# A change to a kernel

A Trainium2 kernel in raw Bass. Each change is traced through the code before it is run; then its result is given, and at the end why.

## The inputs

From the reference program:

~~~python
kernel_name = 'mk_macaron_d1_jaxref_r8_01b902'
~~~

The reference program's inputs, by name, type and shape:

~~~text
L0_attn_x: float32 [1, 1024, 256]
L0_attn_ln1_g: float32 [256]
L0_attn_ln1_b: float32 [256]
L0_attn_ln2_g: float32 [256]
L0_attn_ln2_b: float32 [256]
L0_attn_tm_g: float32 [256]
L0_attn_tm_b: float32 [256]
L0_attn_time_decay: float32 [256]
L0_attn_time_first: float32 [256]
L0_attn_Wk: float32 [256, 256]
L0_attn_Wv: float32 [256, 256]
L0_attn_Wr: float32 [256, 256]
L0_attn_Wo: float32 [256, 256]
L0_attn_bo: float32 [256]
L0_attn_cm_g: float32 [256]
L0_attn_cm_b: float32 [256]
L0_attn_Wck: float32 [256, 1024]
L0_attn_Wcv: float32 [1024, 256]
L0_attn_Wcr: float32 [256, 256]
L0_ffn_norm1_w: float32 [256]
L0_ffn_norm2_w: float32 [256]
L0_ffn_wq: float32 [256, 2048]
L0_ffn_wk: float32 [256, 512]
L0_ffn_wv: float32 [256, 512]
L0_ffn_wo: float32 [2048, 256]
L0_ffn_gate_w: float32 [256, 8]
L0_ffn_w1: float32 [8, 256, 512]
L0_ffn_w3: float32 [8, 256, 512]
L0_ffn_w2: float32 [8, 512, 256]
~~~

## The kernel

This version passes the check below. Parts that the changes do not touch are left out, as marked.

~~~python
from contextlib import ExitStack
import numpy as np
import concourse.bass as bass
from concourse import mybir
F32 = mybir.dt.float32
F32R = mybir.dt.float32r
BF16 = mybir.dt.bfloat16
F16 = mybir.dt.float16
I32 = mybir.dt.int32
U32 = mybir.dt.uint32
ALU = mybir.AluOpType
ACT = mybir.ActivationFunctionType
AX = mybir.AxisListType
P = 128
T, D = 1024, 256
NT, DC = T // P, D // P
HEADS, KVH, HD = 16, 4, 128
REP = HEADS // KVH
E, F = 8, 512
# ... lines 20 to 23 left out
IC = RI // P
HALF = 512
SCALE = float(1.0 / np.sqrt(HD))
EPS, EPS_RWKV = 1e-5, 1e-12
# ... lines 28 to 30 left out
ROUND = 12582912.0
RES = 0
# ... lines 33 to 38 stand in the diff
def scores_us(w):
    return 3 * sum(max(0.111, 0.006 + 0.00044 * (hi - lo)) for lo, hi in scores_at(w // P - 1)[1])
def group_order(more, opening=False, carry=False):
    steps = {}
    def add(engine, step, us, place, *before):
# ... lines 44 to 91 left out
        before = [(what, *blocks[n - 1][:2]) for what in ("project", "crossed", "straight", "rotated")] if n else [None] * 4
# ... lines 93 to 100 left out
    if opening:
        for t in range(4, NT):
            place = t - 2.5 if t == NT - 1 else 0.1 + 0.25 * (t - 4)
# ... lines 104 to 115 left out
    for step, before in later:
# ... lines 117 to 122 left out
        for step, (engine, us, at, before) in steps.items():
# ... lines 124 to 136 left out
        engine, us, _, _ = steps[step]
# ... lines 138 to 142 left out
EARLY = 2
# ... lines 144 to 155 left out
    found, n, last = {}, 0, [None, None]
# ... lines 157 to 162 left out
_first = [("k", 0)] + [("q0", k) for k in range(REP)]
# ... lines 164 to 166 left out
def opening():
    pe, act, dve, pool = [], [], [], []
    blocks, early = len(_first), len(_first) + REP
    for n in range(blocks):
# ... lines 171 to 186 stand in the diff
        pool += [("times_sines", *_first[n])] if n < blocks else []
        pool += [("qk_low", *_first[n - 2])] if 0 <= n - 2 < blocks and on_pool(n - 2) else []
    return {"PE": pe, "ACT": act, "DVE": dve, "Pool": pool}
FIRST = opening()
# ... lines 191 to 199 left out
def constants():
# ... lines 201 to 203 left out
    rope = np.concatenate([np.concatenate([cos, cos]), np.concatenate([-sin, sin])], axis=1)
    ident = np.eye(P, dtype=np.float32)
    r = np.arange(P)
    mask = np.where(r[None, :] <= r[:, None], 0.0, -BIG).astype(np.float32)
    before = (r[:, None] < r[None, :]).astype(np.float32) / P
# ... lines 209 to 225 left out
def macaron(nc, a, out, scratch):
    rows_dram, y_dram, xsave_dram = scratch
    with ExitStack() as ctx:
        def sb(name, shape, dt=F32, c=ctx):
            return c.enter_context(nc.sbuf_tensor(name, shape, dt))
        def sem(name):
            return ctx.enter_context(nc.semaphore(name))
        ps = ctx.enter_context(nc.psum_tensor("ps", [P, 8, 512], F32))
        h = sb("h", [P, NT, D])
        rope = sb("rope", [P, 2, T])
# ... lines 236 to 256 left out
        probs = sb("probs", [P, 2, REP, T])
# ... lines 258 to 262 left out
        ident = square[:, 0, :]
# ... lines 264 to 269 left out
        cols = sb("cols", [P, 2, 8])
        gate = sb("gate", [P, DC, E])
        place16 = sb("place16", [P, P], F16)
        stats = sb("stats", [P, NT, 6])
        meanvar = sb("meanvar", [P, NT, 2])
        mean = sb("mean", [P, NT])
        var = sb("var", [P, 2, NT])
        std = sb("std", [P, 2, NT])
        rstd = sb("rstd", [P, 2, NT])
# ... lines 279 to 281 left out
        with ExitStack() as phase:
            tokT = sb("tokT", [P, 2, DC, T], F32R, c=phase)
# ... lines 284 to 287 left out
            crossed = sb("crossed", [P, 2, HALF], c=phase)
            probsT = sb("probsT", [P, 3, 2, REP * P], F32R, c=phase)
            attnT = sb("attnT", [P, 2, 2, REP * P], F32R, c=phase)
            w_in = sb("w_in", [P, DC, REP * HD + HD], c=phase)
            with ExitStack() as routing_phase:
# ... lines 293 to 302 stand in the diff
            w1 = experts[:, :, 0:DC * F].rearrange("p e (c n) -> p e c n", c=DC)
            w3 = experts[:, :, DC * F:2 * DC * F].rearrange("p e (c n) -> p e c n", c=DC)
# ... lines 305 to 330 left out
            xT_low = sb("xT_low", [P, DC, 1 + T], F32R, c=phase)
# ... lines 332 to 335 left out
        with ExitStack() as phase:
# ... lines 337 to 347 left out
            kT_high = sb("kT_high", [P, IC, HALF], F32R, c=phase)
            kT_low = sb("kT_low", [P, IC, HALF], F32R, c=phase)
            xT_high = sb("xT_high", [P, DC, 1 + T], F32R, c=phase)
            rg = sb("rg", [P, NT // 2, 2 * D], c=phase)
            decT = sb("decT", [P, NT, D], c=phase)
            sb("values_in_place", [P, 1016], c=phase)
            Wvg = sb("Wvg", [P, DC, D], c=phase)
# ... lines 355 to 367 stand in the diff
            "tokT_high scores_ready max_ready exp_done rowinv_ready pool_step "
            "turn_done probsT_high probsT_low pv_done attnT_high attnT_low squared out_ps out_added "
            "logits_ps routing_ps pick_ready gap_ready gap_exp in_tile marked sources_ps token_ready row_ready "
            "rows_ready rows_stored base_ready x_sum hT_done hT_out rstd_ready gate_ready "
            "xs_turned xsT_high xsT_ready up_done silu_done hid_ready hid_turned hidT_ready down_done ys_ready "
# ... lines 373 to 379 stand in the diff
        added = [sem("added_even"), sem("added_odd")]
        expert_in = [sem(f"expert_in_{e}") for e in range(E)]
        pair_in = [sem(f"pair_in_{n}") for n in range(NT // 2)]
        PAR = [(NS + 1) // 2, NS // 2]
        x_dram = a["L0_attn_x"].rearrange("a (t p) d -> p (a t) d", p=P)
        out_dram = out.rearrange("a (t p) d -> p (a t) d", p=P)
        xsave = xsave_dram.rearrange("(t p) d -> p t d", p=P)
# ... lines 387 to 394 left out
        def column(name):
            return a[name].rearrange("(c p) -> p c", p=P)
        def softmax_n(gg, i, hd):
            if gg % KVH == 0 and i < EARLY:
                return gg * SOFT + (hd * EARLY + i if hd < REP else EARLY * REP)
# ... lines 400 to 406 stand in the diff
                self.users, self.last = slot_users(order)
                self.first = first = order is FIRST
                self.qk0 = 10 * KVH * f + (0 if first else len(_first) + 10 * g + (1 if g else 0))
                self.qk = {}
                for step in order["PE"]:
                    if step[0] == "project":
                        self.qk[step[1:]] = len(self.qk)
            def slot(self, step):
                return self.users[step][0]
            def v_bank(self, t):
                return V_BANK[t] if t < len(V_BANK) else 2 * self.slot(("v", t, 0))
# ... lines 418 to 424 stand in the diff
                return self.qk0 + self.qk[block]
        def out_bank(i, k, order):
            return 6 + (i + k) % 2 if i == NT - 1 and order is ORDERS[False] else 6 + i % 2
        def qk_place(what, k):
            if what in ("k", "kk"):
                return REP * HD, k, keysT[:, :, k * HALF:(k + 1) * HALF]
            half = int(what[1])
            return k * HD, half, queriesT[:, :, k, half * HALF:(half + 1) * HALF]
        block = ctx.enter_context(nc.Block())
# ... lines 434 to 445 stand in the diff
            def load_expert(e):
                sp.dma_start(w1[:, e], a["L0_ffn_w1"][e].rearrange("(c p) n -> p c n", p=P)).then_inc(expert_in[e], 16)
                sp.dma_start(w3[:, e], a["L0_ffn_w3"][e].rearrange("(c p) n -> p c n", p=P)).then_inc(expert_in[e], 16)
                sp.dma_start(w2[:, e], a["L0_ffn_w2"][e].rearrange("(c p) n -> p c n", p=P)).then_inc(expert_in[e], 16)
            def attention_weights(f):
                def load(g, first=False):
                    gg = f * KVH + g
                    sp.dma_start(w_in[:, :, 0:REP * HD], wq_d[:, :, bass.ds(g, 1), :]).then_inc(S["qkv_in"], 16)
# ... lines 454 to 459 stand in the diff
                        load_constants()
                    sp.dma_start(wo_in[:], wo_d[:, bass.ds(g, 1), :, :]).then_inc(S["wo_in"], 16)
                if f == 0:
                    load(0, True)
# ... lines 464 to 471 stand in the diff
                    load(g)
            def mixing_weights():
                for n, name in enumerate(("ln1_g", "ln1_b", "ln2_g", "ln2_b", "bo", "time_decay")):
# ... lines 475 to 489 left out
            def moe(f):
                sp.wait_ge(S["projected_qk"], 10 * KVH * (f + 1))
                load_expert(0)
                sp.wait_ge(S["scores_ready"], SOFT * KVH * (f + 1))
                for e in (1, 5, 6, 7):
                    load_expert(e)
                sp.wait_ge(S["pv_done"], NT * KVH * (f + 1))
# ... lines 497 to 500 left out
                sp.dma_start(x, x_dram if f == 0 else xsave).then_inc(S["x_back"], 16)
# ... lines 502 to 506 left out
                for n in range(NT // 2):
                    pair = slice(2 * n, 2 * n + 2)
                    sp.dma_start(x[:, pair, :], y_choices[0, :, pair, :]).then_inc(pair_in[n], 16)
                    sp.dma_start(second[:, pair, :], y_choices[1, :, pair, :]).then_inc(pair_in[n], 16)
            attention_weights(0)
# ... lines 512 to 517 stand in the diff
                sp.dma_start(out_dram[:, 2 * n:2 * n + 2, :], x[:, 2 * n:2 * n + 2, :]).then_inc(S["stored"], 16)
            sp.wait_ge(S["stored"], 16 * (NT // 2))
        @block.gpsimd
        def _(pool):
            def split(g_n, dst, src, arrived, need, signal):
                pool.wait_ge(S[arrived], need * (g_n + 1))
                one = ones[:, 0:1].rearrange("p (a b) -> p a b", a=1).broadcast_to([P, src.shape[1], src.shape[2]])
                pool.tensor_tensor(dst[:, 0], src, one, ALU.mult).then_inc(S[signal], 1)
                pool.wait_ge(S[signal], 2 * g_n + 1)
                pool.tensor_tensor(dst[:, 1], src, dst[:, 0].bitcast(F32), ALU.subtract).then_inc(S[signal], 1)
            def group(f, g, order):
                grp = Group(f, g, order)
                for what, i, k in order["Pool"]:
                    if what == "wo_split":
                        continue
                    if what == "w_split":
                        pool.wait_ge(S["projected_qk"], grp.qk_n(("q1", REP - 1)) + 1)
                        split(grp.gg + 1, w_qkv, w_in[:], "qkv_in", 32, "w_split")
                        continue
                    _, half, dst = qk_place(i, k)
                    n, (direct, across) = grp.qk_n((i, k)), grp.terms((i, k))
                    if what == "qk_low":
                        pool.wait_ge(S["qk_high"], len(_first) * f + grp.qk[i, k] + 1)
                        if grp.qk[i, k] or f:
                            pool.wait_ge(S["qk_ready"], n)
                        pool.tensor_tensor(dst[:, 1], direct, dst[:, 0].bitcast(F32), ALU.subtract
                                           ).then_inc(S["qk_ready"], 1)
                        continue
                    pool.wait_ge(S["cross_ready"], n + 1)
                    if what == "times_sines":
                        pool.tensor_tensor(across, across, rope[:, 1, half * HALF:(half + 1) * HALF], ALU.mult
                                           ).then_inc(S["sines_in"], 1)
                        continue
                    r = n - len(_first) * (f + 1)
                    pool.tensor_tensor(across, across, rope[:, 1, half * HALF:(half + 1) * HALF], ALU.mult
                                       ).then_inc(S["rotated"], 1)
                    pool.wait_ge(S["rotated"], 3 * r + 1)
                    pool.wait_ge(S["straight_ready"], n + 1)
                    pool.tensor_tensor(dst[:, 0], direct, across, ALU.add).then_inc(S["rotated"], 1)
                    pool.wait_ge(S["rotated"], 3 * r + 2)
                    pool.tensor_tensor(direct, direct, across, ALU.add).then_inc(S["rotated"], 1)
                    pool.wait_ge(S["rotated"], 3 * r + 3)
                    pool.tensor_tensor(dst[:, 1], direct, dst[:, 0].bitcast(F32), ALU.subtract).then_inc(S["qk_ready"], 1)
                if order is SECOND or order is ORDERS[True]:
                    if g:
                        pool.wait_ge(S["out_ps"], 2 * NT * grp.gg)
                    else:
                        pool.wait_ge(S["v_done_ps"], NT * (f + 1))
                    split(grp.gg + 1, w_o[(grp.gg + 1) % 2], wo_in[:], "wo_in", 16, "wo_split")
            def first_weights(f):
                pool.wait_ge(S["w_split"], 2 * KVH * f + 1)
                pool.tensor_tensor(w_qkv[:, 1], w_in[:], w_qkv[:, 0].bitcast(F32), ALU.subtract).then_inc(S["w_split"], 1)
            def value_weights(f):
                pool.wait_ge(S["wv_high"], f + 1)
                pool.tensor_tensor(w_v[:, 1], wv_in[:], w_v[:, 0].bitcast(F32), ALU.subtract).then_inc(S["wv_low"], 1)
# ... lines 573 to 586 stand in the diff
                group(f, KVH - 1, ORDERS[False])
# ... lines 588 to 600 left out
            def moe(f):
# ... lines 602 to 610 left out
                        scatter(f, tau - 1)
# ... lines 612 to 620 stand in the diff
            attention(1)
            moe(1)
        @block.scalar
        def _(act):
            n_std = [0]
            def sqrt(k=1):
                n_std[0] += 1
                act.wait_ge(S["var_ready"], n_std[0])
                act.activation(std[:, 0:k, :], var[:, 0:k, :], ACT.Sqrt).then_inc(S["std_ready"], 1)
            def group(f, g, order):
                grp = Group(f, g, order)
                gg = grp.gg
                for what, i, k in order["ACT"]:
                    if what == "crossed":
                        n, (_, across), s = grp.qk_n((i, k)), grp.terms((i, k)), grp.slot(("project", i, k))
                        scale = SCALE if i in ("k", "kk") else 1.0
# ... lines 637 to 642 stand in the diff
                        act.activation(across[64:128, :], ps[0:64, 2 * s, :], ACT.Copy, scale=scale
                                       ).then_inc(S["cross_ready"], 1)
                    if what == "qk_high":
# ... lines 646 to 651 stand in the diff
                    if what == "exp":
# ... lines 653 to 658 stand in the diff
                                       bias=negmax[:, m:m + 1], scale=-1.0, accum_out=rowsum[:, r:r + 1]).then_inc(S["exp_done"], 1)
                    if what == "high":
                        m = turns_before(i) + k
                        act.wait_ge(S["turn_done"], TURNS * gg + m + 1)
                        act.activation(probsT[:, m % 3, 0, :], ps[:, 4 + m % 2, :], ACT.Copy).then_inc(S["probsT_high"], 1)
                    if what == "attn_high":
                        act.wait_ge(S["pv_done"], NT * gg + i + 1)
                        act.activation(attnT[:, i % 2, 0, :], ps[:, 6 + i % 2, :], ACT.Copy).then_inc(S["attnT_high"], 1)
                    if what == "hT_out":
                        act.wait_ge(S["hT_done"], NT * f + i + 1)
                        act.activation(hT[:, i].rearrange("p c n -> p (c n)"), ps[:, i % 3, 0:D], ACT.Copy
                                       ).then_inc(S["hT_out"], 1)
            def first_weights(f):
                act.wait_ge(S["qkv_in"], 32 * (KVH * f + 1))
                act.activation(w_qkv[:, 0], w_in[:], ACT.Copy).then_inc(S["w_split"], 1)
# ... lines 674 to 693 stand in the diff
                    group(f, g, ORDERS[True])
                group(f, KVH - 1, ORDERS[False])
            def split_up(f, tau, k, e):
# ... lines 697 to 699 left out
                block = slice(k * DC * F, (k + 1) * DC * F)
                act.activation(parts13[:, par, 0, block], experts[:, bass.ds(e, 1), block], ACT.Copy
# ... lines 702 to 707 stand in the diff
                                   scale=cols[:, c, N2:N2 + 1]).then_inc(S["xsT_high"], 1)
# ... lines 709 to 712 left out
            def take_hid(f, tau):
                act.wait_ge(S["hid_turned"], NS * f + tau + 1)
                act.activation(hidT[:, tau % 2, :], ps[:, 6, :], ACT.Copy).then_inc(S["hidT_ready"], 1)
            def take_ys(f, tau):
# ... lines 717 to 720 left out
                act.activation(ys[:, par, :], ps[:, 7, 0:D], ACT.Copy).then_inc(S["ys_ready"], 1)
# ... lines 722 to 725 left out
            def moe(f):
                sqrt()
                act.wait_ge(S["rstd_ready"], f + 1)
                for t in range(NT):
                    act.activation(rows_out[:, t, :], h[:, t, :], ACT.Copy, scale=rstd[:, 0, t:t + 1]).then_inc(S["rows_ready"], 1)
# ... lines 731 to 784 left out
            def deviations(level, half, k=1):
                n_std[0] += 1
                cols4 = slice(4 * half, 4 * half + 4)
# ... lines 788 to 804 left out
            def take(half):
                act.wait_ge(S["z_turned"], 1 + half)
                for c in range(DC):
                    act.activation(xT[:, c, 1 + half * HALF:1 + (half + 1) * HALF], ps[:, 4 + 2 * half + c, :], ACT.Identity,
                                   scale=cols[:, c, TMG:TMG + 1], bias=cols[:, c, TMB:TMB + 1]).then_inc(S["xT_taken"], 1)
            def mix_shifted(half):
                place = slice(half * HALF, (half + 1) * HALF)
# ... lines 812 to 817 left out
            def high(half):
                for c in range(DC):
                    place = slice(1 + half * HALF, 1 + (half + 1) * HALF)
# ... lines 821 to 836 left out
            def receptance(n):
# ... lines 838 to 840 left out
                if n >= 4:
                    act.wait_ge(S["cv_used"], n - 3)
                act.activation(rg[:, n % 4, 0:D], ps[:, n % 4, 0:D], ACT.Sigmoid).then_inc(S["cr_sig"], 1)
            def rwkv():
                act.wait_ge(S["small_in"], 16 * 4)
                act.activation(cr_high[:], Wcr[:], ACT.Copy).then_inc(S["wk_high"], 1)
                act.wait_ge(S["xT_edge"], 1)
                act.activation(xT_high[:, :, 0:1], xT[:, :, 0:1], ACT.Copy).then_inc(S["xT_high"], 1)
# ... lines 849 to 883 left out
                first_weights(1)
# ... lines 885 to 898 stand in the diff
        def _(dve):
            steps = [0]
            def link(ins):
                steps[0] += 1
# ... lines 903 to 957 stand in the diff
                dve.wait_ge(S["out_added"], REP * NT * KVH * (f + 1))
            def group(f, g, order):
                grp = Group(f, g, order)
                gg = grp.gg
                for what, i, k in order["DVE"]:
                    if what == "straight":
# ... lines 964 to 966 left out
                        if order is FIRST and grp.qk[i, k] >= 4:
                            dve.wait_ge(S["qk_ready"], n - 3)
                        dve.scalar_tensor_tensor(out=direct, in0=ps[:, 2 * s, :],
                                                 scalar=SCALE if i in ("k", "kk") else 1.0,
                                                 in1=rope[:, 0, half * HALF:(half + 1) * HALF],
                                                 op0=ALU.mult, op1=ALU.mult).then_inc(S["straight_ready"], 1)
                    if what == "qk_sum":
                        n, (direct, across) = grp.qk_n((i, k)), grp.terms((i, k))
                        dve.wait_ge(S["sines_in"], len(_first) * f + grp.qk[i, k] + 1)
                        dve.wait_ge(S["straight_ready"], n + 1)
                        dve.tensor_tensor(direct, direct, across, ALU.add).then_inc(S["qk_sum"], 1)
                    if what == "qk_low":
                        n, (direct, _), (_, _, dst) = grp.qk_n((i, k)), grp.terms((i, k)), qk_place(i, k)
                        dve.wait_ge(S["qk_high"], len(_first) * f + grp.qk[i, k] + 1)
# ... lines 981 to 986 stand in the diff
                                          ).then_inc(S["v_low"], 1)
                    if what == "max":
                        s, w, m = 2 * grp.slot(("scores", i, k)), (i % NT + 1) * P, (i % 2) * REP + k
# ... lines 990 to 995 left out
                    if what == "low":
                        m = turns_before(i) + k
                        dve.wait_ge(S["probsT_high"], TURNS * gg + m + 1)
                        dve.tensor_tensor(probsT[:, m % 3, 1, :], ps[:, 4 + m % 2, :], probsT[:, m % 3, 0, :].bitcast(F32),
                                          ALU.subtract).then_inc(S["probsT_low"], 1)
                    if what == "attn_low":
                        m = (i % 4) * REP
                        dve.wait_ge(S["attnT_high"], NT * gg + i + 1)
                        dve.tensor_tensor(attnT[:, i % 2, 1, :], ps[:, 6 + i % 2, :], attnT[:, i % 2, 0, :].bitcast(F32),
                                          ALU.subtract).then_inc(S["attnT_low"], 1)
                        dve.reciprocal(rowinv[:, m:m + REP], rowsum[:, m:m + REP]).then_inc(S["rowinv_ready"], 1)
                    if what == "added":
# ... lines 1008 to 1010 left out
                        for hd in (2 * k, 2 * k + 1):
                            if hd:
                                dve.wait_ge(S["out_added"], REP * (NT * gg + i) + hd)
                            dve.scalar_tensor_tensor(out=h[:, i % NT, :], in0=ps[:, out_bank(i, k, order), (hd % 2) * D:(hd % 2 + 1) * D],
                                                     scalar=rowinv[:, m + hd:m + hd + 1], in1=h[:, i % NT, :],
                                                     op0=ALU.mult, op1=ALU.add).then_inc(S["out_added"], 1)
# ... lines 1017 to 1114 left out
                dve.tensor_scalar(var[:, 0, :], var[:, 1, :], EPS, None, ALU.add).then_inc(S["var_ready"], 1)
# ... lines 1116 to 1159 left out
            def spread(level, half):
                n_std[0] += 1
                cols4 = slice(4 * half, 4 * half + 4)
# ... lines 1163 to 1168 left out
            def invert(level, half, n, k=1):
                cols4 = slice(4 * half, 4 * half + 4)
                dve.wait_ge(S["std_ready"], n)
                link(dve.reciprocal(inverse_of[:, level, 0:k, cols4], deviation[:, level, 0:k, cols4]))
            def shift(level, half):
                cols4 = slice(4 * half, 4 * half + 4)
# ... lines 1175 to 1190 left out
            def mix(half):
                place, next_place = slice(half * HALF, (half + 1) * HALF), slice(1 + half * HALF, 1 + (half + 1) * HALF)
# ... lines 1193 to 1217 left out
            def low(half):
                place = slice(1 + half * HALF, 1 + (half + 1) * HALF)
# ... lines 1220 to 1232 left out
                        dve.tensor_tensor(relu[:, n % 4, :], relu[:, n % 4, :], relu[:, n % 4, :], ALU.mult).then_inc(S["ck_sq"], 1)
# ... lines 1234 to 1238 left out
            def gated_value(n):
                dve.wait_ge(S["cr_sig"], n + 1)
                dve.wait_ge(S["cv_done"], n + 1)
                link(dve.tensor_tensor(rg[:, n % 4, 0:D], rg[:, n % 4, 0:D], ps[:, 4 + n % 4, 0:D], ALU.mult))
                dve.tensor_tensor(x[:, n, :], x[:, n, :], rg[:, n % 4, 0:D], ALU.add).then_inc(S["cv_used"], 1)
                dve.wait_ge(S["cv_used"], n + 1)
                return dve.bn_stats(stats[:, n, :], x[:, n, :])
            def rwkv():
# ... lines 1247 to 1315 left out
                dve.wait_ge(S["dve_step"], step)
# ... lines 1317 to 1329 left out
                dve.wait_ge(S["dve_step"], step)
# ... lines 1331 to 1335 left out
                gated_value(0)
                gated_value(1)
                low(1)
# ... lines 1339 to 1350 stand in the diff
            attention(1)
# ... lines 1352 to 1371 stand in the diff
                    group(f, g, ORDERS[True])
                group(f, KVH - 1, ORDERS[False])
# ... lines 1374 to 1380 left out
            def group(f, g, order):
                grp = Group(f, g, order)
                gg = grp.gg
                every = slice(None)
                for step in order["PE"]:
                    what, i, k = step
                    if step in grp.users:
# ... lines 1388 to 1391 left out
                        if user is not None and user[0] == "scores":
                            pe.wait_ge(S["exp_done"], softmax_n(of.gg, user[1], user[2]) + 1)
                        elif user is not None and user[0] == "v":
# ... lines 1395 to 1404 stand in the diff
                            last = products(ps[:, grp.v_bank(i), :], parts(tokT, c, slice(i * P, (i + 1) * P)), parts(w_v, c),
                                            c == 0, c == DC - 1)
                        last.then_inc(S["v_done_ps"], 1)
                    if what == "project":
                        pe.wait_ge(S["w_split"], 2 * (gg + (1 if i in ("q1", "kk") or order is FIRST else 2)))
# ... lines 1410 to 1414 left out
                    if what == "scores":
                        if order is FIRST and i == 0:
                            pe.wait_ge(S["qk_ready"], 10 * gg + k + 2)
                        elif i % NT == 0 and k == 0 and order is not FIRST:
                            pe.wait_ge(S["qk_ready"], 10 * (gg + i // NT) + 5)
                        if i == 4:
                            pe.wait_ge(S["qk_ready"], 10 * gg + 6 + k + 1)
# ... lines 1422 to 1511 left out
            def down(f, tau):
# ... lines 1513 to 1518 left out
                for c in range(FC):
                    place = slice(2 * DC * F + c * D, 2 * DC * F + (c + 1) * D)
# ... lines 1521 to 1580 left out
            def squares_in(th):
                for ic in range(IC):
# ... lines 1583 to 1587 left out
                    for c in range(DC):
                        if ic == 0:
                            pe.wait_ge(S["xT_low"], 1 + DC * th + c + 1)
                        place, key_of = slice(th * HALF, (th + 1) * HALF), slice(ic * P, (ic + 1) * P)
# ... lines 1592 to 1594 left out
                for t in range(4):
                    n = th * 4 + t
                    pe.wait_ge(S["ck_relu"], th * IC + 4 + t + 1)
                    place = slice(1 + n * P, 1 + (n + 1) * P)
# ... lines 1599 to 1602 left out
            def value(n):
                pe.wait_ge(S["kT_ready"], IC * (n // 4 + 1))
                if n >= 4:
                    pe.wait_ge(S["cv_used"], n - 3)
                place = slice(n % 4 * P, (n % 4 + 1) * P)
                for ic in range(IC):
                    last = products(ps[:, 4 + n % 4, 0:D], [kT_high[:, ic, place], kT_low[:, ic, place]],
                                    [cv_high[:, ic], cv_low[:, ic]], ic == 0, ic == IC - 1)
                last.then_inc(S["cv_done"], 1)
            def rwkv():
# ... lines 1613 to 1641 left out
                value(0)
                value(1)
                value(2)
                pe.wait_ge(S["cr_sig"], 4)
# ... lines 1646 to 1653 stand in the diff
            attention(1)
            moe(1)
_INS = ["L0_attn_x", "L0_attn_ln1_g", "L0_attn_ln1_b", "L0_attn_ln2_g", "L0_attn_ln2_b", "L0_attn_tm_g",
        "L0_attn_tm_b", "L0_attn_time_decay", "L0_attn_time_first", "L0_attn_Wv", "L0_attn_Wr", "L0_attn_Wo",
# ... lines 1658 to 1667 left out
    for name, value in given.items():
# ... lines 1669 to 1678 left out
~~~

## The check

Each version is built for the chip and then run in the instruction-level simulator with its race detector on. The run must end, and the outputs must be finite and agree with the reference within bounds. A version can fail by a data race, a semaphore race, a deadlock, NaN or inf, wrong values, a read of memory that it has not written, or a refusal by the build. The simulator fills memory that was never written with NaN and refuses most reads of bytes that still belong to an earlier tile.

## Change 1, to the kernel above

~~~diff
--- before.py
+++ after.py
@@ -33,6 +33,7 @@
 TURNS = NT * (NT + 1) // 2
 SOFT = NT * REP
 SPINS = (9, 18, 15, 54, 40, 12)
+OPENING_SPINS = 20
 def turns_before(i):
     return i * (i + 1) // 2
 HOP = 0.24
@@ -171,16 +172,22 @@
         pe += [("project", *_first[n])]
         if n >= 2:
             pe += [("v", n - 2, 0)]
+    pe += [("late_turn", t, 0) for t in range(NT // 2, NT)]
     for k in range(REP):
         pe += [("scores", i, k) for i in range(EARLY)]
         pe += [("v", 3 + k, 0)] if k < REP - 1 else []
     for n in range(early):
         act += [("crossed", *_first[n])] if n < blocks else []
+        act += [("late_sqrt", 0, 0)] if n == 0 else []
         act += [("qk_high", *_first[n - 2])] if 0 <= n - 2 < blocks else []
+        act += [("late_y", t, 0) for t in (2 * n, 2 * n + 1)] if n in (2, 3) else []
+        act += [("late_high", c, 0) for c in range(DC)] if n == 4 else []
         act += [("exp", i, n - 4) for i in range(EARLY) if 0 <= n - 4 < REP]
         act += [("v_high", n - 5, 0)] if 0 <= n - 5 < 4 else []
         dve += [("straight", *_first[n])] if n < blocks else []
         dve += [("qk_sum", *_first[n - 1])] if 0 <= n - 1 < blocks else []
+        dve += [("late_h", 0, 0)] if n == 1 else []
+        dve += [("late_low", c, 0) for c in range(DC)] if n == 5 else []
         dve += [("qk_low", *_first[n - 2])] if 0 <= n - 2 < blocks and not on_pool(n - 2) else []
         dve += [("max", i, n - 4) for i in range(EARLY) if 0 <= n - 4 < REP]
         dve += [("v_low", n - 5, 0)] if 0 <= n - 5 < 4 else []
@@ -293,10 +300,11 @@
                 hT = sb("hT", [P, NT, DC, P], c=routing_phase)
             w_qkv = sb("w_qkv", [P, 2, DC, REP * HD + HD], F32R, c=phase)
             wo_in = sb("wo_in", [P, REP, D], c=phase)
-            w_o = [sb("w_o_even", [P, 2, REP, D], F32R, c=phase), None]
+            w_o = [None, None]
             with ExitStack() as opening_phase:
                 w_v = sb("w_v", [P, 2, DC, KVH * HD], F32R, c=opening_phase)
             w_o[1] = sb("w_o_odd", [P, 2, REP, D], F32R, c=phase)
+            w_o[0] = sb("w_o_even", [P, 2, REP, D], F32R, c=phase)
         wv_in = straight
         with ExitStack() as phase:
             experts = sb("experts", [P, E, 3 * DC * F], c=phase)
@@ -355,13 +363,14 @@
             bdW = sb("bdW", [P, DC, D], c=phase)
         relu = mixT[:].rearrange("p c (k n) -> p (c k) n", k=2)
         second = mixT[:].rearrange("p c (t d) -> p (c t) d", d=D)
-        crossed4 = probs[:, 0, :, EARLY * P:EARLY * P + HALF]
+        crossed4 = [crossed[:, 0, :], crossed[:, 1, :], probs[:, 0, 2, EARLY * P:EARLY * P + HALF],
+                    probs[:, 0, 0, EARLY * P:EARLY * P + HALF]]
         straight4 = probs[:, 1, :, EARLY * P:EARLY * P + HALF]
         N1, N2, TMG, TMB, CMG, CMB, TF, TD = range(8)
         OUTER, FIRST_NORM, INNER, LAST_NORM = range(4)
         S = {}
         for name in (
-            "square_in consts_in x_in x_in_last cols_in qkv_in wo_in saved x_back stored "
+            "square_in consts_in x_in x_in_last cols_in n1_in saved_late qkv_in wo_in saved x_back stored "
             "h_ready owner_ready dve_step consts_ready var_ready std_ready y_ready turned xT_ready "
             "w_split wo_split projected_qk v_done_ps wv_in wv_high wv_low cross_ready straight_ready rotated qk_ready v_high v_low "
             "sines_in qk_sum qk_high "
@@ -373,7 +382,7 @@
             "w13_high w13_low wts_ready weighted "
             "rows_in ck_in cv_in small_in wk_high wk_low xT_edge dec_done decsum_ps shift_ready h_normed z_ready z_turned "
             "xT_taken mix_half mix_ready m_done z_sum vs_ps vmix_ready u_done r_done r_ready r_used "
-            "xT_done xT_high xT_low ck_done ck_relu ck_sq kT_high kT_ready cr_done cr_sig cv_done cv_used x_final"
+            "xT_done xT_high xT_low ck_done ck_relu ck_sq kT_high kT_ready cr_done cr_sig cv_done cv_used"
         ).split():
             S[name] = sem(name)
         xs_in = [sem("xs_in_even"), sem("xs_in_odd")]
@@ -400,7 +409,6 @@
             return gg * SOFT + i * REP + hd
         ORDERS = {more: group_order(more, carry=True)[0] for more in (True, False)}
         SECOND = group_order(True, opening=True)[0]
-        TURN_OF = [0, 1]
         class Group:
             def __init__(self, f, g, order):
                 self.gg = f * KVH + g
@@ -418,7 +426,7 @@
             def terms(self, block):
                 n = self.qk[block]
                 if self.first:
-                    return straight4[:, n % 4, :], crossed4[:, n % 4, :]
+                    return straight4[:, n % 4, :], crossed4[n % 4]
                 r = self.qk0 - len(_first) * (self.gg // KVH + 1) + n
                 return straight[:, r % 2, :], crossed[:, r % 2, :]
             def qk_n(self, block):
@@ -434,12 +442,11 @@
         @block.sync
         def _(sp):
             sp.dma_start(x[:, 0:4, :], x_dram[:, 0:4, :]).then_inc(S["x_in"], 16)
-            sp.dma_start(x[:, 4:NT, :], x_dram[:, 4:NT, :]).then_inc(S["x_in_last"], 16)
             def load_constants():
-                for n, name in enumerate(("L0_ffn_norm1_w", "L0_ffn_norm2_w", "L0_attn_tm_g", "L0_attn_tm_b",
+                for n, name in enumerate(("L0_ffn_norm2_w", "L0_attn_tm_g", "L0_attn_tm_b",
                                           "L0_attn_cm_g", "L0_attn_cm_b", "L0_attn_time_first", "L0_attn_time_decay")):
                     with nc.allow_non_contiguous_dma(reason="256 single features"):
-                        sp.dma_start(cols[:, :, n], column(name)).then_inc(S["cols_in"], 16)
+                        sp.dma_start(cols[:, :, 1 + n], column(name)).then_inc(S["cols_in"], 16)
                 sp.dma_start(rope[:], a["c_rope"].rearrange("p (k t) -> p k t", k=2)).then_inc(S["consts_in"], 16)
                 sp.dma_start(small[:], a["c_small"]).then_inc(S["consts_in"], 16)
                 sp.dma_start(gate[:], chunks("L0_ffn_gate_w")).then_inc(S["consts_in"], 16)
@@ -454,6 +461,9 @@
                     sp.dma_start(w_in[:, :, REP * HD:], wk_d[:, :, bass.ds(g, 1), :]).then_inc(S["qkv_in"], 16)
                     if first:
                         sp.dma_start(square[:], a["c_square"].rearrange("p (k n) -> p k n", k=3)).then_inc(S["square_in"], 16)
+                        with nc.allow_non_contiguous_dma(reason="256 single features"):
+                            sp.dma_start(cols[:, :, N1], column("L0_ffn_norm1_w")).then_inc(S["n1_in"], 16)
+                        sp.dma_start(x[:, 4:NT, :], x_dram[:, 4:NT, :]).then_inc(S["x_in_last"], 16)
                     if g == 0:
                         sp.dma_start(wv_in[:], wv_d).then_inc(S["wv_in"], 16)
                     if first:
@@ -464,8 +474,10 @@
                 else:
                     sp.wait_ge(S["m_done"], 1)
                     load(0)
-                    sp.wait_ge(S["x_final"], 1)
-                    sp.dma_start(xsave, x).then_inc(S["saved"], 16)
+                    sp.wait_ge(S["cv_used"], NT // 2)
+                    sp.dma_start(xsave[:, 0:4, :], x[:, 0:4, :]).then_inc(S["saved"], 16)
+                    sp.wait_ge(S["cv_used"], NT)
+                    sp.dma_start(xsave[:, 4:NT, :], x[:, 4:NT, :]).then_inc(S["saved_late"], 16)
                 for g in range(1, KVH):
                     sp.wait_ge(S["w_split"], 2 * (f * KVH + g))
                     sp.wait_ge(S["wo_split"], 2 * (f * KVH + g))
@@ -512,6 +524,7 @@
             moe(0)
             attention_weights(1)
             sp.wait_ge(S["saved"], 16)
+            sp.wait_ge(S["saved_late"], 16)
             moe(1)
             for n in range(NT // 2):
                 sp.wait_ge(S["x_sum"], NT + 2 * n + 2)
@@ -573,14 +586,12 @@
             def attention(f):
                 if f == 0:
                     first_weights(f)
-                value_weights(f)
-                if f == 0:
+                    value_weights(f)
                     pool.wait_ge(S["consts_in"], 16 * 3)
                 group(f, 0, FIRST)
-                if f == 0:
-                    pool.wait_ge(S["qk_ready"], len(_first))
-                    pool.wait_ge(S["consts_ready"], 1)
-                    split(f * KVH, w_o[0], wo_in[:], "wo_in", 16, "wo_split")
+                pool.wait_ge(S["qk_ready"], 10 * KVH * f + len(_first))
+                pool.wait_ge(S["consts_ready"], 1)
+                split(f * KVH, w_o[0], wo_in[:], "wo_in", 16, "wo_split")
                 group(f, 0, SECOND)
                 for g in range(1, KVH - 1):
                     group(f, g, ORDERS[True])
@@ -612,9 +623,9 @@
                 scatter(f, NS - 1)
             def rwkv():
                 pool.wait_ge(S["kT_ready"], 2 * IC)
+                pool.wait_ge(S["h_ready"], NT + NT // 2)
                 first_weights(1)
-                pool.wait_ge(S["wo_split"], 2 * KVH + 1)
-                pool.tensor_tensor(w_o[0][:, 1], wo_in[:], w_o[0][:, 0].bitcast(F32), ALU.subtract).then_inc(S["wo_split"], 1)
+                value_weights(1)
             attention(0)
             moe(0)
             rwkv()
@@ -637,6 +648,10 @@
                         act.wait_ge(S["projected_qk"], n + 1)
                         if order is FIRST and grp.qk[i, k] >= 4:
                             act.wait_ge(S["qk_sum"], len(_first) * f + grp.qk[i, k] - 3)
+                        elif order is FIRST and grp.qk[i, k] == 3 and f:
+                            act.wait_ge(S["saved"], 16)
+                        elif order is SECOND and grp.qk[i, k] == 0:
+                            act.wait_ge(S["qk_ready"], n)
                         elif order is not FIRST:
                             act.wait_ge(S["qk_ready"], n - 1)
                         act.activation(across[0:64, :], ps[64:128, 2 * s, :], ACT.Copy, scale=scale)
@@ -646,6 +661,12 @@
                         (direct, _), (_, _, dst) = grp.terms((i, k)), qk_place(i, k)
                         act.wait_ge(S["qk_sum"], len(_first) * f + grp.qk[i, k] + 1)
                         act.activation(dst[:, 0], direct, ACT.Copy).then_inc(S["qk_high"], 1)
+                    if what == "late_sqrt":
+                        stream_sqrt(1)
+                    if what == "late_y":
+                        take_y(f, i)
+                    if what == "late_high":
+                        token_high(f, 1, i)
                     if what == "v_high":
                         act.wait_ge(S["v_done_ps"], NT * f + i + 1)
                         act.activation(values[:, 0, i, :], ps[:, grp.v_bank(i), :], ACT.Copy).then_inc(S["v_high"], 1)
@@ -653,6 +674,8 @@
                         n, w, slot_n = softmax_n(gg, i, k), (i % NT + 1) * P, grp.slot(("scores", i, k))
                         m, r = (i % 2) * REP + k, (i % 4) * REP + k
                         at, _ = scores_at(i % NT)
+                        if order is FIRST and f:
+                            act.wait_ge(S["saved_late"], 16)
                         act.wait_ge(S["max_ready"], n + 1)
                         act.activation(probs[:, i % 2, k, 0:w],
                                        ps[:, 2 * slot_n:2 * slot_n + 2, :].rearrange("p b n -> p (b n)")[:, at:at + w], ACT.Exp,
@@ -674,20 +697,26 @@
             def value_weights(f):
                 act.wait_ge(S["wv_in"], 16 * (f + 1))
                 act.activation(w_v[:, 0], wv_in[:], ACT.Copy).then_inc(S["wv_high"], 1)
+            def stream_sqrt(half):
+                n_std[0] += 1
+                cols4 = slice(4 * half, 4 * half + 4)
+                act.wait_ge(S["var_ready"], n_std[0])
+                act.activation(std[:, :, cols4], var[:, :, cols4], ACT.Sqrt).then_inc(S["std_ready"], 1)
+            def take_y(f, t):
+                act.wait_ge(S["h_ready"], NT * f + t + 1)
+                act.activation(y[:, t, :], h[:, t, :], ACT.Copy, scale=rstd[:, 1, t:t + 1]).then_inc(S["y_ready"], 1)
+            def token_high(f, half, c):
+                act.wait_ge(S["n1_in"], 16)
+                act.wait_ge(S["turned"], NT * f + 4 * half + 4)
+                act.activation(tokT[:, 0, c, half * HALF:(half + 1) * HALF], ps[:, 2 * c + half, :], ACT.Copy,
+                               scale=cols[:, c, N1:N1 + 1]).then_inc(S["tokT_high"], 1)
+            def stream_start(f):
+                for t in range(NT // 2):
+                    take_y(f, t)
+                for c in range(DC):
+                    token_high(f, 0, c)
+                value_weights(f)
             def attention(f):
-                for t in range(NT):
-                    act.wait_ge(S["h_ready"], NT * f + t + 1)
-                    act.activation(y[:, t, :], h[:, t, :], ACT.Copy, scale=rstd[:, 1, t:t + 1]).then_inc(S["y_ready"], 1)
-                if f == 0:
-                    act.wait_ge(S["cols_in"], 16 * 8)
-                for half in range(2):
-                    act.wait_ge(S["turned"], NT * TURN_OF[f] + 4 * half + 4)
-                    for c in range(DC):
-                        act.activation(tokT[:, 0, c, half * HALF:(half + 1) * HALF], ps[:, 4 + 2 * half + c, :], ACT.Copy,
-                                       scale=cols[:, c, N1:N1 + 1]).then_inc(S["tokT_high"], 1)
-                value_weights(f)
-                if f:
-                    act.wait_ge(S["saved"], 16)
                 group(f, 0, FIRST)
                 group(f, 0, SECOND)
                 for g in range(1, KVH - 1):
@@ -702,6 +731,8 @@
                                ).then_inc(S["w13_high"], 1)
             def take_xs(f, tau):
                 par = tau % 2
+                if tau == 0:
+                    act.wait_ge(S["cols_in"], 16 * 7)
                 act.wait_ge(S["xs_turned"], NS * f + tau + 1)
                 for c in range(DC):
                     act.activation(xsT[:, par, 0, c, :], ps[:, 4 + par, c * P:(c + 1) * P], ACT.Copy,
@@ -885,14 +916,14 @@
                 squares(1)
                 for n in range(4, NT):
                     receptance(n)
-                act.wait_ge(S["wo_in"], 16 * (KVH + 1))
-                act.activation(w_o[0][:, 0], wo_in[:], ACT.Copy).then_inc(S["wo_split"], 1)
+                stream_sqrt(0)
+                stream_start(1)
+            stream_sqrt(0)
             first_weights(0)
-            sqrt(2)
+            stream_start(0)
             attention(0)
             moe(0)
             rwkv()
-            sqrt(2)
             attention(1)
             moe(1)
         @block.vector
@@ -903,55 +934,60 @@
                 ins.then_inc(S["dve_step"], 1)
                 dve.wait_ge(S["dve_step"], steps[0])
             n_std = [0]
-            n_turn = [0]
-            def rstds(k=1):
+            late = [0]
+            def stream_norms(half):
                 n_std[0] += 1
-                dve.wait_ge(S["std_ready"], n_std[0])
-                link(dve.reciprocal(rstd[:, 0:k, :], std[:, 0:k, :]))
-            def aggregate():
-                for t in range(NT):
+                cols4 = slice(4 * half, 4 * half + 4)
+                for t in range(4 * half, 4 * half + 4):
                     last = dve.bn_aggr(meanvar[:, t, :], stats[:, t, :])
                 link(last)
-            def two_norms(eps1, eps2):
-                link(dve.tensor_scalar(var[:, 0, :], meanvar[:, :, 1], eps1, None, ALU.add))
-                link(dve.reciprocal(std[:, 0, :], var[:, 0, :]))
-                link(dve.tensor_tensor(var[:, 1, :], meanvar[:, :, 1], std[:, 0, :], ALU.mult))
-                dve.tensor_scalar(var[:, 1, :], var[:, 1, :], eps2, None, ALU.add).then_inc(S["var_ready"], 1)
-                rstds(2)
+                link(dve.tensor_scalar(var[:, 0, cols4], meanvar[:, cols4, 1], EPS, None, ALU.add))
+                link(dve.reciprocal(std[:, 0, cols4], var[:, 0, cols4]))
+                link(dve.tensor_tensor(var[:, 1, cols4], meanvar[:, cols4, 1], std[:, 0, cols4], ALU.mult))
+                dve.tensor_scalar(var[:, 1, cols4], var[:, 1, cols4], EPS, None, ALU.add).then_inc(S["var_ready"], 1)
+                return n_std[0]
+            def stream(half, n):
+                cols4 = slice(4 * half, 4 * half + 4)
+                dve.wait_ge(S["std_ready"], n)
+                link(dve.reciprocal(rstd[:, :, cols4], std[:, :, cols4]))
+                for t in range(4 * half, 4 * half + 4):
+                    dve.tensor_scalar(h[:, t, :], x[:, t, :], meanvar[:, t, 0:1], rstd[:, 0, t:t + 1],
+                                      ALU.subtract, ALU.mult).then_inc(S["h_ready"], 1)
+            def token_low(f, half, c):
+                place = slice(half * HALF, (half + 1) * HALF)
+                dve.wait_ge(S["n1_in"], 16)
+                dve.wait_ge(S["tokT_high"], 4 * f + 2 * half + c + 1)
+                dve.scalar_tensor_tensor(
+                    out=tokT[:, 1, c, place], in0=ps[:, 2 * c + half, :], scalar=cols[:, c, N1:N1 + 1],
+                    in1=tokT[:, 0, c, place].bitcast(F32), op0=ALU.mult, op1=ALU.subtract).then_inc(S["xT_ready"], 2)
             dve.memset(ones[:], 1.0)
             dve.memset(causal[:, 0:T - P], 0.0)
             link(dve.memset(ones16[:], 1.0 / P))
             def attention(f):
                 if f == 0:
-                    for t in range(NT):
-                        dve.wait_ge(S["x_in" if t < 4 else "x_in_last"], 16)
+                    dve.wait_ge(S["x_in"], 16)
+                    for t in range(NT // 2):
                         last = dve.bn_stats(stats[:, t, :], x[:, t, :])
                     link(last)
-                aggregate()
-                two_norms(EPS, EPS)
-                for t in range(NT):
-                    dve.tensor_scalar(h[:, t, :], x[:, t, :], meanvar[:, t, 0:1], rstd[:, 0, t:t + 1],
-                                      ALU.subtract, ALU.mult).then_inc(S["h_ready"], 1)
-                if f == 0:
+                    stream(0, stream_norms(0))
                     dve.wait_ge(S["square_in"], 16)
                     dve.tensor_copy(square16[:], square[:]).then_inc(S["consts_ready"], 1)
                     link(dve.tensor_copy(causal[:, T - P:T], square[:, 1, :]))
-                    dve.wait_ge(S["cols_in"], 16 * 8)
-                n_turn[0] += 1
-                for half in range(2):
-                    place = slice(half * HALF, (half + 1) * HALF)
+                    dve.wait_ge(S["x_in_last"], 16)
+                    for t in range(NT // 2, NT):
+                        last = dve.bn_stats(stats[:, t, :], x[:, t, :])
+                    link(last)
+                    late[0] = stream_norms(1)
                     for c in range(DC):
-                        dve.wait_ge(S["tokT_high"], 4 * f + 2 * half + c + 1)
-                        dve.scalar_tensor_tensor(
-                            out=tokT[:, 1, c, place], in0=ps[:, 4 + 2 * half + c, :], scalar=cols[:, c, N1:N1 + 1],
-                            in1=tokT[:, 0, c, place].bitcast(F32), op0=ALU.mult, op1=ALU.subtract).then_inc(S["xT_ready"], 2)
+                        token_low(f, 0, c)
+                group(f, 0, FIRST)
+                group(f, 0, SECOND)
                 if f == 0:
                     dve.wait_ge(S["consts_in"], 16 * 3)
+                    dve.wait_ge(S["cols_in"], 16 * 7)
                     for c in range(DC):
                         dve.tensor_scalar(gate[:, c, :], gate[:, c, :], cols[:, c, N2:N2 + 1], None, ALU.mult
                                           ).then_inc(S["gate_ready"], 1)
-                group(f, 0, FIRST)
-                group(f, 0, SECOND)
                 for g in range(1, KVH - 1):
                     group(f, g, ORDERS[True])
                 group(f, KVH - 1, ORDERS[False])
@@ -981,6 +1017,10 @@
                         dve.wait_ge(S["qk_ready"], n)
                         dve.tensor_tensor(dst[:, 1], direct, dst[:, 0].bitcast(F32), ALU.subtract
                                           ).then_inc(S["qk_ready"], 1)
+                    if what == "late_h":
+                        stream(1, late[0])
+                    if what == "late_low":
+                        token_low(f, 1, i)
                     if what == "v_low":
                         dve.wait_ge(S["v_high"], NT * f + i + 1)
                         dve.tensor_tensor(values[:, 1, i, :], ps[:, grp.v_bank(i), :], values[:, 0, i, :].bitcast(F32), ALU.subtract
@@ -1339,12 +1379,16 @@
                 gated_value(2)
                 add_h(2)
                 add_h(3)
-                gated_value(3)
+                link(gated_value(3))
                 squares(1)
-                for n in range(4, NT):
-                    last = gated_value(n)
-                link(last)
-                dve.sem_inc(S["x_final"], 1)
+                stream(0, stream_norms(0))
+                gated_value(4)
+                gated_value(5)
+                for c in range(DC):
+                    token_low(1, 0, c)
+                gated_value(6)
+                link(gated_value(7))
+                late[0] = stream_norms(1)
             attention(0)
             moe(0)
             rwkv()
@@ -1352,20 +1396,22 @@
             moe(1)
         @block.tensor
         def _(pe):
-            n_turn = [0]
-            pe.wait_ge(S["square_in"], 16)
             def spin(n, bank=4):
                 for _ in range(n):
                     pe.matmul(ps[:, bank, :], ones16[:], ones16x4, start=True, stop=True)
+            def turn_tokens(f, t):
+                pe.wait_ge(S["y_ready"], NT * f + t + 1)
+                for c in range(DC):
+                    last = pe.transpose(ps[:, 2 * c + t // 4, (t % 4) * P:(t % 4 + 1) * P], y[:, t, c * P:(c + 1) * P], ident)
+                last.then_inc(S["turned"], 1)
             def attention(f):
-                for t in range(NT):
-                    pe.wait_ge(S["y_ready"], NT * n_turn[0] + t + 1)
-                    for c in range(DC):
-                        last = pe.transpose(ps[:, 4 + 2 * (t // 4) + c, (t % 4) * P:(t % 4 + 1) * P], y[:, t, c * P:(c + 1) * P],
-                                            ident)
-                    last.then_inc(S["turned"], 1)
-                pe.wait_ge(S["xT_ready"], NT * n_turn[0] + 4)
-                n_turn[0] += 1
+                if f == 0:
+                    pe.wait_ge(S["dve_step"], 1)
+                    spin(OPENING_SPINS)
+                    pe.wait_ge(S["square_in"], 16)
+                    for t in range(NT // 2):
+                        turn_tokens(f, t)
+                pe.wait_ge(S["xT_ready"], NT * f + 4)
                 group(f, 0, FIRST)
                 group(f, 0, SECOND)
                 for g in range(1, KVH - 1):
@@ -1395,10 +1441,15 @@
                             pe.wait_ge(S["v_low"], NT * f + user[1] + 1)
                         elif user is not None:
                             pe.wait_ge(S["straight_ready"], of.qk_n(user[1:]) + 1)
+                    if what == "late_turn":
+                        turn_tokens(f, i)
                     if what == "v":
                         if i == 0:
                             pe.wait_ge(S["wv_low"], f + 1)
-                            pe.wait_ge(S["xT_ready"], NT * n_turn[0])
+                            if f:
+                                pe.wait_ge(S["cv_used"], NT)
+                        if i == 4:
+                            pe.wait_ge(S["xT_ready"], NT * (f + 1))
                         if i == 6:
                             pe.wait_ge(S["v_low"], NT * f + 3)
                         for c in range(DC):
@@ -1646,8 +1697,13 @@
                 last_half(1)
                 value(3)
                 squares_in(1)
-                for n in range(4, NT):
-                    value(n)
+                value(4)
+                value(5)
+                pe.wait_ge(S["cr_sig"], NT)
+                for t in range(NT // 2):
+                    turn_tokens(1, t)
+                value(6)
+                value(7)
             attention(0)
             moe(0)
             rwkv()
~~~

### Trace

1. The diff, hunk by hunk.
 - `OPENING_SPINS = 20` is added.
 - `opening()`: FIRST gains `late_turn` (PE), `late_sqrt`, `late_y`, `late_high` (ACT), `late_h`, `late_low` (DVE).
 - Allocation: `w_o_even` moves behind `w_v`/`w_o_odd`.
 - `crossed4` becomes a list: two halves of `crossed`, then `probs[:, 0, 2]` and `probs[:, 0, 0]`.
 - Semaphores: `n1_in` and `saved_late` added, `x_final` removed.
 - SP: the second half of x loads later, N1 gets its own load, `cols_in` drops to 7 loads, and the x save is split in two.
 - Pool: `w_o[0]` is split inside attention for both f; `value_weights(1)` moves to rwkv.
 - ACT: `stream_sqrt`, `take_y`, `token_high`, `stream_start`; waits on `saved` and `cols_in` are moved, and one on `saved_late` is added.
 - DVE: half-wise norms; the waits on `consts_in` and `cols_in` move to after `group(f, 0, SECOND)`.
 - rwkv end: token work is interleaved with values 4 to 7.
 - PE: `turn_tokens` uses banks `2 * c + t // 4`; spins come ahead of `square_in`.

2. Does FIRST deadlock? The `q0` blocks and the `qk_ready` count `10 * gg + k + 2` give five blocks. PE runs the projects and v0 to v2, then late turns 4 to 7, then scores. The late turns need `y_ready` 5 to 8 from ACT n=2 and 3. These need `h_ready` from DVE n=1, which needs `std_ready` from ACT n=0. ACT n=4 `late_high` waits `turned` 8, and DVE n=5 `late_low` follows it. DVE n=4 `max` needs scores, which PE issues after the late turns. No step waits on a later one in this chain. v4 waits `xT_ready` 8, reached by four increments of 2.

3. Do the late turns collide in PSUM? Half 0 uses banks 0 and 2, half 1 banks 1 and 3. Project 0 waits `xT_ready` `NT * f + 4`, so both readers of banks 0 and 2 are finished. Projects use even banks `2 * s`. Scores for i=0 and 1 are 128 and 256 columns wide; their offset and `V_BANK` are left out. If the early scores begin at the bank's start, banks 1 and 3 stay free until `late_low`. Nothing printed shows a conflict.

4. Do the square-root counts match? At f=0, `stream_norms(0)` gives `var_ready` 1, which ACT's opening `stream_sqrt(0)` awaits, and `stream_norms(1)` gives 2, which `late_sqrt` awaits. `late[0]` is 2, and `stream(1, 2)` waits `std_ready` 2. In rwkv both engines take half 0 and then half 1. The columns are disjoint, and the counts close.
 The functions `rstds` and `aggregate` are removed. Whether left-out lines call them is not printed, so nothing rests on that.

5. Does `crossed4` reuse live bytes? Block 4 returns to `crossed[:, 0]`, and ACT waits `qk_sum` 1, the reader of block 0. SECOND's first crossing waits `qk_ready` n, which covers all FIRST blocks. Block 3 at f=1 waits `saved` 16, set after `cv_used` 4. The exps wait `saved_late`. These waits fit x sharing the early part of `probs`; the alias line itself is left out.

6. `w_o[0]` at f=1: `split(4, ...)` waits `wo_in` 80 and then `wo_split` 9. SP's g=1 load waits `wo_split` 10, both increments of that split. Pool first waits `qk_ready` 45, and the later projects stand behind v0, which waits `cv_used` 8. So values 6 and 7 are consumed first. `w_v` now takes the old place of `w_o_even`, which the passing code also wrote at the end of rwkv.

7. rwkv end on PE: `pe.wait_ge(S["cr_sig"], NT)` precedes turns into banks 0 and 2, so the receptance readers are done. Values 6 and 7 use banks 6 and 7. v0 at f=1 waits `cv_used` 8. Token work writes y and tokT while kT is still read; the left-out layout decides whether they overlap.

8. Spins: `dve_step` 1 comes from `link(dve.memset(ones16[:], 1.0 / P))`, ahead of the spins' operand. `square_in` is waited before the first transpose, so `ident` is present.

9. Moved constants, `cols`. Seven loads fill columns 1 to 7. DVE waits 112 before using N2 on the gate. ACT waits 112 at `take_xs` tau 0. N1 has `n1_in` before both `token_high` and `token_low`. These close.

10. Moved constants, `rope`. The writer is `sp.dma_start(rope[:], ...).then_inc(S["consts_in"], 16)`. Before the change, DVE waited `consts_in` 48 ahead of `group(f, 0, FIRST)`. After it, the wait stands after `group(f, 0, SECOND)`. DVE step `straight` in FIRST reads `in1=rope[:, 0, half * HALF:(half + 1) * HALF]`. Does another wait order that read after the DMA?

11. Apart from the `dve_step` waits of `link`, which only DVE itself raises, DVE's own waits before `straight` of block 0 are `x_in`, `std_ready`, `square_in`, `x_in_last`, `n1_in` and `tokT_high`. SP issues all of those loads before `load_constants()`. The Trainium skill's DMA page says transfers are not ordered by queue and only the completion semaphore at its full count shows that the data landed. Issue order gives nothing here: it puts rope behind all of those loads.

12. Is there an order through other engines? `project` of block 0 needs `w_split` 2 and `xT_ready` 4. `w_split` comes from ACT's and Pool's `first_weights`, which depend on `qkv_in`. Pool waits `consts_in` only after `first_weights(f)` and `value_weights(f)`. ACT's `crossed` reads PSUM and signals `cross_ready` without waiting for constants.

13. Could Pool's wait reach DVE through `sines_in`? `times_sines` runs after Pool's `consts_in` wait, and DVE's `qk_sum` of block 0 waits for it. DVE's order is `straight` 0, `straight` 1, then `qk_sum` 0. The first two reads of rope therefore precede that edge. `late_h` also comes after `straight` 1.

14. Lines 964 to 966 at the head of `straight` are left out and unchanged. The visible body needs `n`, `direct`, `s` and `half` from them, plus a wait for the block's PSUM. The passing code had its constants wait before the group. Among the printed lines nothing orders `straight` 0 and 1 after the rope DMA. On an early schedule the same read would find bytes not yet written, but the missing order itself holds on every schedule.

15. The slot and semaphore traces gave no cycle. The fault met first is DVE's read of `rope` in FIRST at f=0 against SP's write of it, because the `consts_in` wait was carried past both opening groups. The race detector should report a data race on SBUF. An unwritten read or NaN ranks second, depending on timing; a left-out layout overlap is only possible.

Verdict before the run: it fails with a data race (chance of passing: 14 in 100).

### Result

The version failed with a data race.

~~~text
RaceCondition: Single-core race (core 0)
READ(rope) without proper synchronization with prior op WRITE(rope) that updates consts_in to 16, but this READ only waited on consts_in >= 0. The prior op is SDMA packets on HWDGE queue of SP (qSPDynamicHW) engines 0,1,2,3,4,5,6,7,8,9,10,11,12,13,14,15 (#14 on engine 0).
Prior Instruction I-66 :  SP DMACopy out=[dt.float32@rope_set:[[2048, 128], [1, 2048]]] in=[dt.float32@in_c_rope_dram_set:[[2048, 128], [1, 2048]]] queue=qSPDynamicHW mode=Copy oob_is_err=True cce_op=AluOpType.bypass single_packet=False ant_dge_precooked=True  update:S[consts_in]+=16
Current Instruction I-4932 : DVE TensorScalarPtr wait:S[cross_ready]>=1 out=[dt.float32@probs_set+4352:[[8192, 128], [1, 512]]] in=[dt.float32@ps_set:[[4096, 128], [1, 512]], 0.08838834764831843, dt.float32@rope_set:[[2048, 128], [1, 512]]] op0=AluOpType.mult reverse0=False op1=AluOpType.mult reverse1=False apply_transpose=False is_tensor_scalar_addr=False is_scalar_tensor_tensor=True is_tensor_tensor_scan=False negate_second_output=False  update:S[straight_ready]++1
~~~

## Trying a fix

Steps 10 to 14 found it: I-4932 is DVE's `straight` of block 0, waiting only `cross_ready` 1 and reading `rope`; I-66 is SP's load raising `consts_in` to 16. DVE needs its own wait for 48 before `group(f, 0, FIRST)`, since three loads share that semaphore.

~~~diff
--- before.py
+++ after.py
@@ -981,8 +981,8 @@
                     for c in range(DC):
                         token_low(f, 0, c)
+                    dve.wait_ge(S["consts_in"], 16 * 3)
                 group(f, 0, FIRST)
                 group(f, 0, SECOND)
                 if f == 0:
-                    dve.wait_ge(S["consts_in"], 16 * 3)
                     dve.wait_ge(S["cols_in"], 16 * 7)
                     for c in range(DC):
~~~

The full count of 48 lands before any DVE read of `rope`, and the later gate scaling stays covered by program order. Pool already waits for 48 before the same group, and no printed load of these constants waits on DVE's opening work, so a deadlock is unlikely. The remaining risk is a fault hidden behind this one, likely in the unprinted `V_BANK` against the late turns in banks 1 and 3, or in left-out aliases. Chance of passing: 83 in 100.

The patched version passed the check.

The pass confirms the missing order: DVE now waits for 48 before its first printed read of `rope`, so the patch cures the fault (the patched version was not run on a chip). It puts one moved wait back and keeps the rest of the change. What it gives up is the chance to run the first two `straight` steps while `small` and `gate` still load. The forecast's doubt about `V_BANK` and aliases was a guess at left-out lines, and no fault of that kind showed.

## Why change 1 failed

The deciding rule is the Trainium skill's DMA page: only the full completion count shows that data landed, and the place in a queue is no substitute for it. Before the change, `dve.wait_ge(S["consts_in"], 16 * 3)` ahead of `group(f, 0, FIRST)` protected these reads. A chip could read stale `rope` bytes without it, so it could be harmed too; the version was not run on one.

The trace in hindsight. The forecast was right, and by the true cause. Step 10 decided it, quoting the `consts_in` wait moved behind SECOND; step 13 correctly found that the Pool edge comes only after `straight` 1. Step 4 is false in a side remark: it says "In rwkv both engines take half 0 and then half 1". ACT's rwkv ends with `stream_sqrt(0)` and `stream_start(1)`, with no square root of half 1; that one is `late_sqrt` inside FIRST of `attention(1)`. The counts still pair. Steps 3, 5, 7 and 14 leaned on left-out lines. For step 14 the message shows the wait that the read carries, `cross_ready>=1`, and reports no wait on the constants. The patched version leaves the code that steps 3, 5, 6 and 7 discuss untouched, so the doubts left there did not fail the check.

To carry over. When a wait for loaded constants is moved later on an engine, list each read of every tensor that the semaphore covers in the instructions now ahead of it, and find another completion edge for the first such read of each tensor.
